# A change to a kernel

A Trainium2 kernel in Tile. Each change is traced through the code before it is run; then its result is given, and at the end why.

## The inputs

The reference program's inputs, by name, type and shape:

~~~text
x: float32 [4, 256, 256]
ctx_1024: float32 [4, 4096, 256]
mask_BxS2_bk0: bool [4, 4096]
L0_xattn_Wq_w: float32 [1024, 256]
L0_xattn_Wq_b: float32 [1024]
L0_xattn_out_w: float32 [256, 1024]
L0_xattn_out_b: float32 [256]
L0_attn_pos: float32 [511, 1, 256]
L0_attn_in_proj_weight: float32 [768, 256]
L0_attn_in_proj_bias: float32 [768]
L0_attn_pos_proj_weight: float32 [256, 256]
L0_attn_pos_proj_bias: float32 [256]
L0_attn_out_proj_weight: float32 [256, 256]
L0_attn_out_proj_bias: float32 [256]
L0_attn_r_w_bias: float32 [16, 16]
L0_attn_r_r_bias: float32 [16, 16]
L0_ffn_g_shared: float32 [256]
L0_ffn_W1_s: float32 [2, 256, 1024]
L0_ffn_b1_s: float32 [2, 1024]
L0_ffn_W2_s: float32 [2, 1024, 256]
L0_ffn_b2_s: float32 [2, 256]
L0_ffn_g_routed: float32 [256]
L0_ffn_W1_r: float32 [8, 256, 1024]
L0_ffn_b1_r: float32 [8, 1024]
L0_ffn_W2_r: float32 [8, 1024, 256]
L0_ffn_b2_r: float32 [8, 256]
L0_ffn_centroids: float32 [256, 8]
L1_xattn_Wq: float32 [256, 256]
L1_xattn_bq: float32 [256]
L1_xattn_Wkv: float32 [256, 512]
L1_xattn_bkv: float32 [512]
L1_xattn_Wo: float32 [256, 256]
L1_xattn_bo: float32 [256]
L1_attn_Wq: float32 [256, 256]
L1_attn_bq: float32 [256]
L1_attn_Wk: float32 [256, 256]
L1_attn_bk: float32 [256]
L1_attn_Wv: float32 [256, 256]
L1_attn_bv: float32 [256]
L1_attn_Wo: float32 [256, 256]
L1_attn_bo: float32 [256]
L1_attn_W1: float32 [256, 1024]
L1_attn_b1: float32 [1024]
L1_attn_W2: float32 [1024, 256]
L1_attn_b2: float32 [256]
L1_attn_g1: float32 [256]
L1_attn_beta1: float32 [256]
L1_attn_g2: float32 [256]
L1_attn_beta2: float32 [256]
L1_ffn_Wq: float32 [256, 256]
L1_ffn_bq: float32 [256]
L1_ffn_Wk: float32 [256, 256]
L1_ffn_bk: float32 [256]
L1_ffn_Wv: float32 [256, 256]
L1_ffn_bv: float32 [256]
L1_ffn_Wo: float32 [256, 256]
L1_ffn_bo: float32 [256]
L1_ffn_g1: float32 [256]
L1_ffn_be1: float32 [256]
L1_ffn_g2: float32 [256]
L1_ffn_be2: float32 [256]
L1_ffn_Wg: float32 [256, 8]
L1_ffn_bg: float32 [8]
L1_ffn_We: float32 [8, 256, 256]
L1_ffn_bexp: float32 [8, 256]
~~~

## The kernel

This version passes the check below. Parts that the changes do not touch are left out, as marked.

~~~python
from contextlib import ExitStack
import numpy as np
import concourse.bacc as bacc
import concourse.bass as bass
import concourse.tile as tile
from concourse import mybir
from concourse.bass_utils import run_bass_kernel_spmd
from concourse.masks import make_identity
F32 = mybir.dt.float32
U8 = mybir.dt.uint8
I32 = mybir.dt.int32
AF = mybir.ActivationFunctionType
ALU = mybir.AluOpType
AX = mybir.AxisListType
P = 128
B = 4
S = 256
NT = B * S
TT = NT // P
D = 256
DC = D // P
NK = 4096
H = 16
HD = D // H
G = 4
SLAB = 512
NS = NK // SLAB
KC = NK // P
FF = 1024
FC = FF // P
NE = 8
SLOT_TILES = (2 * NT + NE * (P - 1)) // P
EPS = 1e-5
EPS_RMS = float(np.finfo(np.float32).eps)
MASKED = -1e30
UNITS = 4
UNIT_MASK = (HD, 0)
UNIT_MAX = (HD + 1, 1)
VW = HD + 1
VC = 4
COLS = [
# ... lines 42 to 47 left out
ROWS = [
    ("x0_ob", D), ("a0_ob", D), ("x1_ob", D), ("a1_ob", D), ("a1_b2", D), ("f1_ob", D), ("f1_bg", NE),
]
CONSTS = [("pick", 4), ("heads", 8), ("before", NE * NE), ("below", P), ("bounds", NE), ("tiles", SLOT_TILES)]
def _at(table):
    out, n = {}, 0
    for name, width in table:
        out[name] = slice(n, n + width)
        n += width
    return out, n
COL_AT, N_COLS = _at(COLS)
ROW_AT, N_ROWS = _at(ROWS)
CONST_AT, N_CONSTS = _at(CONSTS)
class Net:
    def __init__(self, ctx, tc, a, out):
        self.tc, self.nc, self.a, self.out = tc, tc.nc, a, out
        nc = tc.nc
        pool = lambda name, bufs, **kw: ctx.enter_context(tc.tile_pool(name=name, bufs=bufs, **kw))
# ... lines 66 to 71 left out
        self.ident = self.const.tile([P, P], F32, name="ident")
        make_identity(nc, self.ident)
        self.cols = self.const.tile([P, N_COLS], F32, name="cols")
        self.consts = self.const.tile([P, N_CONSTS], F32, name="consts")
        nc.sync.dma_start(self.cols, a["cols"])
        nc.sync.dma_start(self.consts, a["consts"])
        self.ones = self.const.tile([1, P], F32, name="ones")
        nc.vector.memset(self.ones, 1.0)
        self.all_ones = self.const.tile([P, P], F32, name="all_ones")
        nc.vector.memset(self.all_ones, 1.0)
    def block(self, ctx, name, sc=(2, 2), mm=3):
        psum = bass.MemoryType.PSUM
        new = lambda n, bufs, **kw: ctx.enter_context(
            self.tc.tile_pool(name=f"{name}_{n}", bufs=bufs, reuse_waits="tile", **kw)
        )
        self.ps_sc = new("ps_sc", sc[0], space=psum)
        self.sc_banks = sc[1]
        self.ps_mm = new("ps_mm", mm, space=psum)
        self.ps_o = new("ps_o", 1, space=psum)
        self.act = new("sb", 1)
        return self.act
    def col(self, name, i=0):
        at = COL_AT[name].start + i
        return self.cols[:, at : at + 1]
    def row(self, name):
        at = ROW_AT[name]
        n = at.stop - at.start
        return self.load(self.act, name, [1, n], self.a["rows"][:, at])
    def konst(self, name):
        return self.consts[:, CONST_AT[name]]
    def name(self, what):
        self.n += 1
        return f"{what}_{self.n}"
    def mm_tile(self, what="mm"):
        return self.ps_mm.tile([P, 512], F32, tag="mm", name=self.name(what))
    def sc_tile(self, what="sc"):
        return self.ps_sc.tile([P, self.sc_banks, 512], F32, tag="sc", name=self.name(what))
    def load(self, pool, name, shape, src, tag=None, bufs=None):
        t = pool.tile(shape, F32, tag=tag or name, name=self.name(name), bufs=bufs)
        self.nc.sync.dma_start(t, src)
        return t
    def load_w(self, pool, name, tag=None, bufs=None):
        src = self.a[name]
        k, n = src.shape
        return self.load(pool, name, [P, k // P, n], src.rearrange("(k p) n -> p k n", p=P), tag, bufs)
    def evacuate(self, dst, src, bias=None):
        self.turn ^= 1
        if self.turn:
            if bias is None:
                self.nc.vector.tensor_copy(dst, src)
            else:
                self.nc.vector.tensor_scalar(dst, src, bias, None, ALU.add)
        elif bias is None:
            self.nc.scalar.copy(dst, src)
        else:
            self.nc.scalar.activation(dst, src, AF.Identity, bias=bias)
    def contract(self, out, pairs, bias=None):
        nc = self.nc
        if bias is not None:
            pairs = [*pairs, (self.ones[:, : out.shape[0]], bias)]
        for i, (w, m) in enumerate(pairs):
            nc.tensor.matmul(out, w, m, start=i == 0, stop=i == len(pairs) - 1)
    def rsqrt_parts(self, v, eps):
        nc = self.nc
        shape = [P, v.shape[1]]
        new = lambda i, dtype=F32: self.small.tile(shape, dtype, tag=f"rs{i}", name=self.name(f"rs{i}"), bufs=3)
# ... lines 138 to 150 left out
    def rsqrt(self, v, eps):
        *_, r = self.rsqrt_parts(v, eps)
        return r
    def twice_normed(self, x, z, zn):
        nc = self.nc
        small = lambda what, shape: self.small.tile(shape, F32, tag=what, name=self.name(what))
# ... lines 157 to 178 left out
    def normed(self, x, out, tiles=range(TT)):
        nc = self.nc
        n = len(tiles)
        stats = self.small.tile([P, n, 6], F32, tag="bn", name=self.name("bn"))
        mv = self.small.tile([P, n, 2], F32, tag="mv", name=self.name("mv"))
# ... lines 184 to 186 left out
        rstd = self.rsqrt(mv[:, :, 1], EPS)
        for k, i in enumerate(tiles):
            nc.vector.tensor_scalar(
                out[:, i, :], x[:, i, :], mv[:, k, 0:1], rstd[:, k : k + 1], ALU.subtract, ALU.mult
            )
        return out
    def tokens(self, what, pool=None, bufs=None):
        return (pool or self.act).tile([P, TT, D], F32, tag=what, name=self.name(what), bufs=bufs)
    def transposed(self, src, what, scale=None, shift=None, pool=None):
        nc = self.nc
        out = (pool or self.act).tile([P, DC, NT], F32, tag=what, name=self.name(what))
# ... lines 198 to 212 left out
    def top2(self, score, logit, pool=None):
# ... lines 214 to 217 left out
        more, same = (pool.tile(shape, F32, tag=f"top{i}", name=self.name(f"top{i}")) for i in range(2))
# ... lines 219 to 221 left out
        before = self.konst("before").unsqueeze(1).to_broadcast([P, n, NE * NE])
        nc.vector.tensor_tensor(more, other(logit), own(logit), ALU.is_gt)
        nc.vector.tensor_tensor(same, other(score), own(score), ALU.is_equal)
        step = pool.tile([P, n, NE * NE], F32, tag="top2", name=self.name("top2"))
# ... lines 226 to 228 left out
        rank = pool.tile([P, n, NE], F32, tag="rank", name=self.name("rank"))
# ... lines 230 to 232 left out
    def halves(self, dsts, ps, bias, m, scalar_only=False):
        nc = self.nc
        for half, dst in enumerate(dsts):
            b, own = self.col(bias, 2 * m + half), self.col("half", half)
            if half and not scalar_only:
                nc.vector.tensor_scalar(dst, ps, own, b, ALU.mult, ALU.add)
            else:
                nc.scalar.activation(dst, ps, AF.Identity, bias=b, scale=own)
    def output_row(self, w, value_bias, bias):
        ps = self.mm_tile("ob")
        pairs = [(self.col(value_bias, u), w[:, u, :]) for u in range(UNITS)]
        row = self.row(bias)
        self.contract(ps[0:1, :D], [*pairs, (self.ones[:, :1], row)])
        self.nc.scalar.copy(row, ps[0:1, :D])
        return row
    def negated_maxima(self, pool):
        out = []
        for half in range(2):
            out.append(pool.tile([P, S // P, P], F32, tag=f"negm{half}", name=self.name("negm")))
            self.nc.gpsimd.memset(out[half], 0.0)
        return out
    def turned(self, ps, src):
        for t in range(S // P):
            self.nc.tensor.transpose(ps[:, t * P : (t + 1) * P], src[:, t, :], self.ident)
        return ps[:, :S]
    def sums(self, pool, acc, o):
# ... lines 259 to 264 left out
        rec = pool.tile([P, S // P, 4], F32, tag="rec", name=self.name("rec"), bufs=2)
        nc.vector.reciprocal(rec, ps.rearrange("p (t j) -> p t j", j=4))
        wide = pool.tile([P, S // P, P], F32, tag="wide", name=self.name("wide"), bufs=2)
# ... lines 268 to 270 left out
        return wide
    def project_out(self, ctx, w, row, i, into, first=0):
        ps = self.mm_tile("po")
        self.contract(ps[:, :D], [(ctx[:, u, i * P : (i + 1) * P], w[:, u, :]) for u in range(UNITS)], row)
        into(first + i, ps[:, :D])
    def l0_xattn(self, x):
        nc, a = self.nc, self.a
        with ExitStack() as ctx:
# ... lines 279 to 282 left out
            qT = pool.tile([P, 8, NT], F32, name="x0_qT")
# ... lines 284 to 293 left out
            for b in range(B):
                prod = self.sc_tile("gram")
                for n in range(4):
                    t = pool.tile([P, 8, D + 1], F32, tag="ctx", name=self.name("ctx"), bufs=3)
# ... lines 298 to 301 left out
                    for c in range(8):
                        for m in range(DC):
                            nc.tensor.matmul(
                                prod[:, m, : D + 1],
                                t[:, c, m * P : (m + 1) * P],
                                t[:, c, :],
                                start=n == 0 and c == 0,
                                stop=n == 3 and c == 7,
                            )
                gram = pool.tile([P, DC, D + 1], F32, tag="gram", name=self.name("gram"), bufs=2)
                nc.vector.tensor_copy(gram, prod[:, :, : D + 1])
                gw = pool.tile([P, DC, 1024], F32, tag="gw", name=self.name("gw"), bufs=2)
# ... lines 314 to 319 left out
                sums = pool.tile([1, 2, 1024], F32, tag="sums", name=self.name("sums"), bufs=2)
# ... lines 321 to 328 left out
                kv = pool.tile([P, 8, P], F32, tag="kv", name=self.name("kv"), bufs=2)
# ... lines 330 to 342 left out
                for i in range(2 * b, 2 * b + 2):
# ... lines 344 to 351 left out
                    e = pool.tile([P, 2, 512], F32, tag="e", name=self.name("e"), bufs=2)
                    eh = e.rearrange(heads, d=64)
                    mx = self.small.tile([P, H], F32, tag="x0m", name=self.name("x0m"))
# ... lines 355 to 357 left out
                    sm = self.small.tile([P, H], F32, tag="x0s", name=self.name("x0s"))
# ... lines 359 to 361 left out
                    eT = pool.tile([P, 8, P], F32, tag="eT", name=self.name("eT"), bufs=2)
# ... lines 363 to 371 left out
    def l0_attn(self, x):
        nc, a = self.nc, self.a
        with ExitStack() as ctx:
# ... lines 375 to 379 left out
            bias = pool.tile([P, 4 * D], F32, name="a0_bias")
            nc.sync.dma_start(bias, a["a0_bias"].partition_broadcast(P))
            nc.vector.tensor_add(bias[:, :D], bias[:, :D], bias[:, 3 * D :])
            qrb = pool.tile([P, DC], F32, name="a0_qrb")
            nc.vector.tensor_add(qrb, self.cols[:, COL_AT["a0_qb"]], self.cols[:, COL_AT["a0_rr"]])
            NR = 2 * B - 1
            enc = pool.tile([P, DC, 8, NR], F32, name="a0_enc")
            pT = pool.tile([P, DC, NR], F32, name="a0_posT")
# ... lines 388 to 399 left out
            qrT = pool.tile([P, DC, NT], F32, name="a0_qrT")
# ... lines 401 to 406 left out
            qkv = pool.tile([P, TT, 3 * D], F32, name="a0_qkv")
            bd = pool.tile([P, TT, DC, 8 * NR], F32, name="a0_bd")
# ... lines 409 to 426 left out
            for half in range(2):
                own = qkv.rearrange("p (t f) n -> p t f n", f=2)[:, :, half, :]
                sc = pool.tile([P, B, H, B], F32, tag="sc0", name=self.name("sc0"), bufs=2)
                for t in range(B):
                    prod = pool.tile([P, B, D], F32, tag="prod", name=self.name("prod"), bufs=2)
# ... lines 432 to 440 left out
                m = self.small.tile([P, B * H], F32, tag="m0", name=self.name("m0"))
# ... lines 442 to 447 left out
                for t in range(B):
                    prod = pool.tile([P, B, D], F32, tag="prod", name=self.name("prod"), bufs=2)
# ... lines 450 to 466 left out
    def place(self, pool, kept, chosen, gates):
# ... lines 468 to 470 left out
        def new(shape, dtype=F32, into=pool):
            n[0] += 1
            return into.tile(shape, dtype, name=self.name(f"place{n[0]}"))
# ... lines 474 to 490 left out
        tiles, base, end = new([P, NE]), new([P, NE]), new([P, NE])
# ... lines 492 to 499 left out
        slots = new([P, 2, TT], mybir.dt.uint32, into=kept)
        shares = new([P, 2, TT], into=kept)
        wide = lambda t: t.unsqueeze(2).to_broadcast([P, TT, NE])
        for side, (shift, pick) in enumerate(((-2.0 * SLOT_TILES * P, ALU.min), (1.0, ALU.max))):
            at, best, own = new([P, TT, NE]), new([P, TT]), new([P, TT])
            nc.vector.scalar_tensor_tensor(at, pos, shift, chosen, op0=add, op1=mul)
# ... lines 506 to 514 left out
            past, self.konst("tiles").unsqueeze(2).to_broadcast(every), end.unsqueeze(1).to_broadcast(every), ALU.is_ge
        )
        expert = new([P, SLOT_TILES])
        nc.vector.tensor_reduce(expert, past, AX.X, add)
        nc.vector.tensor_scalar(expert, expert, float(NE - 1), None, ALU.min)
        nc.vector.tensor_tensor(
            past, expert.unsqueeze(2).to_broadcast(every), self.konst("tiles")[:, :NE].unsqueeze(1).to_broadcast(every),
# ... lines 522 to 527 left out
        part = pool.tile(each, F32, tag="h", name=self.name("part"), bufs=2)
        first = self.cols[:, COL_AT["f0_b1"]][:, : NE * FC].rearrange("p (e f) -> p f e", f=FC)
        nc.gpsimd.tensor_tensor(
            part, past.unsqueeze(2).to_broadcast(each), first.unsqueeze(1).to_broadcast(each), mul
        )
        bias = new([P, SLOT_TILES, FC], into=kept)
        nc.vector.tensor_reduce(bias, part, AX.X, add)
        return slots, shares, where, bias
    def l0_ffn(self, x):
        nc, a = self.nc, self.a
        with ExitStack() as ctx:
# ... lines 539 to 543 left out
            zero = pool.tile([P, D], F32, name="f0_zero")
# ... lines 545 to 548 left out
            gates = pool.tile([P, TT, NE + 2], F32, name="f0_gates")
            nc.gpsimd.memset(gates, 1.0)
            chosen = pool.tile([P, TT, NE], F32, name="f0_chosen")
            u = self.normed(x, self.tokens("xn"))
            w1_all, w2_all = (pool.tile([P, NE, DC * FF], F32, name=f"f0_w{n}_all") for n in (1, 2))
            with self.tc.tile_pool(name="f0_shared", bufs=1, reuse_waits="tile") as first:
                weights = {}
                def shared_weights(e):
                    weights[e] = (
                        self.load(first, "w1", [P, DC, FF], a["f0_W1_s"][e].rearrange("(k p) n -> p k n", p=P)),
                        self.load(first, "w2", [P, FC, D], a["f0_W2_s"][e].rearrange("(k p) n -> p k n", p=P)),
                    )
                shared_weights(0)
                uT = self.transposed(u, "xT", pool=first)
                score = first.tile([P, TT, NE], F32, name="f0_score")
                ps = self.mm_tile("cs")
# ... lines 565 to 568 left out
                logit = first.tile([P, TT, NE], F32, name="f0_logit")
# ... lines 570 to 572 left out
                nc.vector.reciprocal(score, score)
                nc.vector.tensor_copy(chosen, self.top2(score, logit, first))
                total = self.small.tile([P, TT], F32, tag="total", name=self.name("total"))
                nc.vector.tensor_reduce(total, score, AX.X, ALU.add)
# ... lines 577 to 579 left out
                ms = self.small.tile([P, TT], F32, tag="ms", name=self.name("ms"))
                for i in range(TT):
                    sq = first.tile([P, D], F32, tag="sq", name=self.name("sq"), bufs=2)
# ... lines 583 to 586 left out
                for i in range(TT):
                    nc.gpsimd.tensor_add(x[:, i, :], x[:, i, :], u[:, i, :])
                    nc.vector.tensor_scalar(u[:, i, :], u[:, i, :], r[:, i : i + 1], None, ALU.mult)
                sT = self.transposed(u, "xT", "f0_gs", pool=first)
                slots, shares, where, bias = self.place(first, pool, chosen, gates[:, :, :NE])
                for side in range(2):
                    for i in range(TT):
# ... lines 594 to 597 left out
                for i in range(TT):
                    ps = self.mm_tile("gT")
                    nc.tensor.transpose(ps[: NE + 2, :P], gates[:, i, :], self.ident)
                    gT = self.small.tile([NE + 2, P], F32, tag="gT", name=self.name("gT"))
# ... lines 602 to 605 left out
                for e in range(2):
# ... lines 607 to 619 left out
                    for n in range(4):
                        cols = slice(n * 256, (n + 1) * 256)
                        h = first.tile([P, FC, 256], F32, tag="h", name=self.name("h"), bufs=2)
# ... lines 623 to 633 left out
            tiles = ctx.enter_context(self.tc.tile_pool(name="f0_tiles", bufs=1, reuse_waits="tile"))
            w1_all, w2_all = (w.rearrange("p e n -> p (e n)") for w in (w1_all, w2_all))
            at, rT, hs, hT = {}, {}, {}, {}
            def take(t):
                src = tiles.tile([P, D], F32, tag="row", name=self.name("row"), bufs=4)
                nc.sync.dma_start(src, rows[t * P : (t + 1) * P, :])
                return src
            def turn_rows(t, src):
                ps = self.ps_o.tile([P, 512], F32, tag="o", name=self.name("rT"))
                for k in range(DC):
                    nc.tensor.transpose(ps[:, k * P : (k + 1) * P], src[:, k * P : (k + 1) * P], self.ident)
                rT[t] = tiles.tile([P, DC, P], F32, tag="rT", name=self.name("rT"), bufs=2)
                for k in range(DC):
                    nc.vector.tensor_scalar(
                        rT[t][:, k, :], ps[:, k * P : (k + 1) * P], self.col("f0_gr", k), None, ALU.mult
                    )
            def first_layer(t):
                at[t] = nc.tensor.value_load(where[0:1, t : t + 1], min_val=0, max_val=(NE - 1) * DC * FF)
                hs[t] = tiles.tile([P, FF], F32, tag="hs", name=self.name("hs"), bufs=2)
                for n in range(2):
                    sc = self.sc_tile("h")[:, 0, :]
                    self.contract(sc, [(rT[t][:, k, :], w1_all[:, bass.ds(at[t] + k * FF + n * 512, 512)]) for k in range(DC)])
                    if n:
                        nc.scalar.copy(hs[t][:, n * 512 :], sc)
                    else:
                        nc.vector.tensor_copy(hs[t][:, :512], sc)
            def turn_hidden(t):
                hT[t] = tiles.tile([P, FC, P], F32, tag="hT", name=self.name("hT"), bufs=2)
                for n in range(2):
                    ps = self.mm_tile("hT")
                    for q in range(4):
                        f = 4 * n + q
                        nc.tensor.transpose(ps[:, q * P : (q + 1) * P], hs[t][:, f * P : (f + 1) * P], self.ident)
                    for q in range(4):
                        f = 4 * n + q
                        nc.scalar.activation(
                            hT[t][:, f, :], ps[:, q * P : (q + 1) * P], AF.Gelu, bias=bias[:, t, f : f + 1]
                        )
            def second_layer(t):
                ps = self.mm_tile("ro")
                self.contract(ps[:, :D], [(hT[t][:, f, :], w2_all[:, bass.ds(at[t] + f * D, D)]) for f in range(FC)])
                y = tiles.tile([P, D], F32, tag="y", name=self.name("y"), bufs=2)
                nc.vector.tensor_copy(y, ps[:, :D])
                nc.sync.dma_start(results[t * P : (t + 1) * P, :], y)
# ... lines 678 to 691 left out
            for i in range(TT):
                for side in range(2):
                    y = tiles.tile([P, D], F32, tag="back", name=self.name("back"), bufs=4)
# ... lines 695 to 702 left out
    def l1_xattn(self, x, next_norms):
        nc, a = self.nc, self.a
        UN = B * UNITS
        STEPS = KC // 2
        ALL = UN * STEPS
        AHEAD = STEPS + 2
        HALF = NK // 2
        with ExitStack() as ctx:
# ... lines 711 to 713 left out
            masked = pool.tile([P, B * KC], U8, name="x1_masked")
            nc.sync.dma_start(masked, a["mask"])
            added = pool.tile([P, B * KC], F32, name="x1_added")
# ... lines 717 to 720 left out
            q = pool.tile([P, B, UNITS, S], F32, name="x1_q")
            negm = self.negated_maxima(pool)
            with self.tc.tile_pool(name="x1_in", bufs=1, reuse_waits="tile") as first:
                wq = self.load_w(first, "x1_wq")
                xn = self.normed(x, self.tokens("xn", first))
                xT = self.transposed(xn, "xT", pool=first)
                for m in range(DC):
                    for n in range(2):
# ... lines 729 to 735 left out
            main = ctx.enter_context(self.tc.tile_pool(name="x1_main", bufs=1, reuse_waits="tile"))
            kT, v, mx, qm, slabs = {}, {}, {}, {}, {}
            def columns(out, w, m, start):
                for j in range(4):
                    own = slice(32 * j, 32 * j + 32)
                    nc.tensor.matmul(out[own], w[:, own], m, start=start, stop=not start, tile_position=(0, 32 * j))
            def fetch(n):
                if n < len(loads):
                    b, s = loads[n][1], loads[n][-1]
                    t = main.tile([P, DC, SLAB], F32, tag="slab", name=self.name("slab"), bufs=3)
                    nc.sync.dma_start(
                        t, a["ctxT"][b, :, s * SLAB : (s + 1) * SLAB].rearrange("(k p) n -> p k n", p=P)
                    )
                    slabs[loads[n]] = t
            def bank(step, what):
                if step < -AHEAD:
                    return self.mm_tile(what)
                return self.ps_o.tile([P, 512], F32, tag="f", name=self.name(what))
            def project_k(step, b, m, s, k):
                slab = slabs["k", b, m, s]
                part, at = s // 4, s % 4 * SLAB
                if at == 0 and k == 0:
                    for half in range(2):
                        kT[b, 2 * m + half, part] = main.tile([P, HALF], F32, tag="kT", name=self.name("kT"), bufs=10)
# ... lines 760 to 764 left out
                if k == 1:
                    self.halves([t[:, at : at + SLAB] for t in own], ps, "x1_bk", m, scalar_only=True)
                    rows = away[b : b + 1, s * SLAB : (s + 1) * SLAB].partition_broadcast(4)
                    for half, t in enumerate(own):
                        nc.sync.dma_start(
                            t[UNIT_MASK[half] : P : 32, at : at + SLAB], rows.rearrange("j o n -> j (o n)")
                        )
            def project_v(step, b, s, c):
                slab = slabs["v", b, s]
                if c == 0:
                    v[b, s] = t = main.tile([P, VC * H * VW + 32 - VW], F32, tag="v", name=self.name("v"), bufs=10)
# ... lines 776 to 782 left out
                if c % 2:
                    dst = v[b, s][:, (c - 1) * H * VW : (c + 1) * H * VW].rearrange("p (h w) -> p h w", w=VW)
                    nc.scalar.copy(dst[:, :, :HD], ps.rearrange("p (h d) -> p h d", d=HD))
            loads, between, held = [], {}, [None]
            for b in range(B):
                work = [("k", b, 0, s) for s in range(NS)] + [("k", b, 1, s) for s in range(NS // 2)]
                work += [("v", b, s) for s in range(NS)]
                work += [("k", b, 1, s) for s in range(NS // 2, NS)]
                step = b * UNITS * STEPS - AHEAD - 24
                for item in work:
                    for i in range(2 if item[0] == "k" else VC):
                        between[step] = (item, i, len(loads))
                        step += 1
                    loads.append(item)
            def fill(step):
                if step in between:
                    item, i, n = between[step]
                    if i == 0:
                        fetch(n + 2)
                    (project_k if item[0] == "k" else project_v)(step, *item[1:], i)
            def close_maxima(un):
                b, u = divmod(un, UNITS)
                half = u % 2
                nm = negm[half]
                at = nm.rearrange("p t (j c) -> p t j c", c=32)[:, :, :, UNIT_MAX[half]]
                nc.vector.tensor_reduce(at, mx.pop(un), AX.X, ALU.max, negate=True)
            def turn_maxima(un):
                b, u = divmod(un, UNITS)
                qm[un] = main.tile([P, S], F32, tag="qm", name=self.name("qm"), bufs=2)
                nc.vector.tensor_add(qm[un], self.turned(self.mm_tile("nm"), negm[u % 2]), q[:, b, u, :])
            def into(i, ps):
                nc.vector.tensor_add(x[:, i, :], ps, x[:, i, :])
            def scores(un, k, j, c, into):
                b, u = divmod(un, UNITS)
                rows = slice(32 * j, 32 * j + 32)
                at = (2 * k + c) * P
                nc.tensor.matmul(
                    into[:, c * S : (c + 1) * S],
                    kT[b, u, at // HALF][rows, at % HALF : at % HALF + P],
                    qm[un][rows, :],
                    start=True,
                    stop=True,
                )
            def bounds(un, k, j, into):
                b, u = divmod(un, UNITS)
                rows = slice(32 * j, 32 * j + 32)
                t, part = k % 2, k // 2
                at = part * SLAB
                nc.tensor.matmul(
                    into,
                    q[rows, b, u, t * P : (t + 1) * P],
                    kT[b, u, at // HALF][rows, at % HALF : at % HALF + SLAB],
                    start=True,
                    stop=True,
                )
            def rows(t, on, ahead, probs):
# ... lines 839 to 841 left out
                sc_bank, mm_bank = lambda: self.sc_tile()[:, 0, :], lambda: self.mm_tile("mx")
                sc = {j: turn(i, sc_bank, mm_bank) for i, j in enumerate(on)}
                bd = {j: turn(i, mm_bank, sc_bank) for i, j in enumerate(ahead)}
                for j in sc:
                    scores(un, k, j, 0, sc[j])
# ... lines 847 to 850 left out
                for j in sc:
                    probs[j] = main.tile([P, 512], F32, tag="probs", name=self.name("probs"), bufs=8)
                    nc.scalar.activation(probs[j], sc[j], AF.Exp, scale=0.25)
                for j in bd:
                    if un2 not in mx:
                        mx[un2] = main.tile([P, S // P, 4, NS], F32, tag="mx", name=self.name("mx"), bufs=2)
                    nc.vector.tensor_reduce(mx[un2][:, k2 % 2, j, k2 // 2 : k2 // 2 + 1], bd[j], AX.X, ALU.max)
            def weigh(t, probs, acc):
                un, k = divmod(t, STEPS)
                b, u = divmod(un, UNITS)
                for c in range(2):
                    chunk = 2 * k + c
                    for j in range(4):
                        at = (chunk % VC * H + 8 * (u // 2) + 4 * (u % 2) + j) * VW
                        nc.tensor.matmul(
                            acc[32 * j : 32 * j + 32, :S],
                            v[b, chunk // VC][:, at : at + 32],
                            probs[j][:, c * S : (c + 1) * S],
                            start=k == 0 and c == 0,
                            stop=k == STEPS - 1 and c == 1,
                            tile_position=(0, 32 * j),
                        )
            with self.tc.manual_schedule():
# ... lines 874 to 878 left out
                for t in range(-AHEAD, ALL + 2):
                    probs, o = {}, None
                    on, ahead = 0 <= t < ALL, t + AHEAD < ALL
                    if on and ahead:
                        rows(t, (0, 1), (2, 3), probs)
                    elif on:
# ... lines 885 to 887 left out
                    if last:
                        if (t - 1) % STEPS == 0:
                            acc = self.ps_o.tile([P, 512], F32, tag="o", name=self.name("acc"))
                        weigh(t - 1, last, acc)
                        if t % STEPS == 0:
                            o = main.tile([P, S], F32, tag="osb", name=self.name("osb"), bufs=2)
                            nc.scalar.copy(o, acc[:, :S])
                    if on and ahead:
                        rows(t, (2, 3), (0, 1), probs)
                    fill(t)
                    un, k = divmod(t + AHEAD, STEPS)
                    if k == STEPS - 1 and un < UN:
                        close_maxima(un)
                    if k == 0 and 0 < un <= UN:
                        turn_maxima(un - 1)
                    if rec is not None:
                        b, u = divmod(rec[0], UNITS)
                        nc.vector.tensor_mul(q[:, b, u, :], rec[1], self.turned(self.mm_tile("rec"), rec[2]))
                        rec = None
                        if u == UNITS - 1:
                            for i in range(S // P):
                                self.project_out(q[:, b], wo, ob, i, into, 2 * b)
                        if b == 0 and u == UNITS - 1:
                            norm = self.twice_normed(x[:, : S // P, :], *next_norms)
                    elif norm is not None:
                        norm = norm if next(norm, None) else None
                    if o is not None:
                        rec = (t // STEPS - 1, o, self.sums(main, acc, o))
                    last = probs
        return x
    def l1_self(self, x, out, first):
        nc, a = self.nc, self.a
        NB = S // P
        with ExitStack() as ctx:
            pool = self.block(ctx, "l1", sc=(2, 1), mm=2)
            def tile(tag, shape, bufs):
                return pool.tile(shape, F32, tag=tag, name=self.name(tag), bufs=bufs)
# ... lines 925 to 930 left out
            we = pool.tile([P, DC, NE, D], F32, name="f1_we")
# ... lines 932 to 934 left out
            affine = pool.tile([P, 4, D], F32, name="f1_affine")
            nc.sync.dma_start(affine.rearrange("p a d -> p (a d)"), a["f1_affine"].partition_broadcast(P))
            negm = self.negated_maxima(pool)
            def bank(what):
                return self.ps_o.tile([P, 512], F32, tag="piece", name=self.name(what), bufs=2)
            own = lambda b: x[:, NB * b : NB * (b + 1), :]
            q, k, v, att, zs, rows = {}, {}, {}, {}, {}, {}
            def root(var):
                parts = self.rsqrt_parts(var, EPS)
                yield 0.0, 0.8, 0.0
                next(parts)
                yield 0.0, 1.4, 0.0
                return next(parts)
            def moments(src):
                stats = pool.tile([P, NB, 6], F32, tag="st", name=self.name("st"), bufs=3)
                mv = pool.tile([P, NB, 2], F32, tag="mo", name=self.name("mo"), bufs=3)
                for t in range(NB):
                    nc.vector.bn_stats(stats[:, t, :], src[:, t, :])
                    nc.vector.bn_aggr(mv[:, t, :], stats[:, t, :])
                r = yield from root(mv[:, :, 1])
                return mv, r
            def apply(src, mv, r, dst):
                for t in range(NB):
                    nc.vector.tensor_scalar(
                        dst[:, t, :], src[:, t, :], mv[:, t, 0:1], r[:, t : t + 1], ALU.subtract, ALU.mult
                    )
            def turn(src, scale=None, shift=None):
# ... lines 962 to 975 left out
                return dst
            def values(key, w, xT):
                v[key] = t = tile("v", [P, NB, H, 32], 3)
                nc.gpsimd.memset(t[:, :, :, HD:], 0.0)
                nc.gpsimd.memset(t[:, :, :, HD : HD + 1], 1.0)
                ps = bank("v")
                for i in range(NB):
                    self.contract(ps[:, i * D : (i + 1) * D], [(xT[:, c, i * P : (i + 1) * P], w[:, c, :]) for c in range(DC)])
                nc.scalar.copy(t[:, :, :, :HD], ps.rearrange("p (i h d) -> p i h d", i=NB, d=HD))
            def heads(w, xT, m, ps):
                self.contract(ps, [(w[:, c, m * P : (m + 1) * P], xT[:, c, :]) for c in range(DC)])
            def rotated(dst, ws, biases, xT, m, one):
                ps = bank("ro")
                for i, w in enumerate(ws):
                    heads(w, xT, m, ps[:, i * S : (i + 1) * S])
                for half in range(2):
                    u = 2 * m + half
                    ts = []
                    for i, bias in enumerate(biases):
                        t = tile(f"ro{i}", [P, S], 2)
                        nc.vector.scalar_tensor_tensor(
# ... lines 997 to 1001 left out
                    nc.gpsimd.tensor_add(dst[:, u, :], *ts)
            def projected(key, wo, row):
                ps = bank("po")
                for t in range(NB):
                    pairs = [(att[key][:, u, t * P : (t + 1) * P], wo[:, u, :]) for u in range(UNITS)]
                    self.contract(ps[:, t * D : (t + 1) * D], pairs, row)
                return ps
            flat = lambda t: t.rearrange("p t d -> p (t d)")
            def before_first(b):
                if b == 0:
                    zs[0, b], zn = first
                else:
                    z = zs[0, b] = tile("z", [P, NB, D], 5)
                    zn = tile("n", [P, NB, D], 3)
                    yield from self.twice_normed(own(b), z, zn)
                    yield 0.0, 0.8, 6.0
                zT = turn(zn, "a1_g1", "a1_be1")
                yield 0.5, 0.0, 2.0
                q[0, b], k[0, b] = (tile(n, [P, UNITS, S], 3) for n in "qk")
                for m in range(DC):
                    rotated(q[0, b], (wq1, wqs1), ("a1_bq", "a1_bqs"), zT, m, False)
                    yield 1.8, 2.0, 0.0
                    rotated(k[0, b], (wk1, wks1), ("a1_bk", "a1_bks"), zT, m, True)
                    yield 1.8, 2.0, 0.0
                values((0, b), wv1, zT)
                yield 1.8, 0.0, 4.0
            def after_first(b):
                if b == 0:
                    rows[0] = self.output_row(wo1, "a1_bv", "a1_ob")
                    yield 1.8, 0.0, 1.0
                ps = projected((0, b), wo1, rows[0])
                y = tile("y", [P, NB, D], 2)
                nc.vector.tensor_add(flat(y), ps, flat(zs.pop((0, b))))
                nc.gpsimd.tensor_add(flat(own(b)), flat(y), flat(own(b)))
                yield 4.4, 0.7, 0.0
                mv, r = yield from moments(y)
                yn = tile("n", [P, NB, D], 3)
                apply(y, mv, r, yn)
                yield 0.0, 1.5, 6.0
                yT = turn(yn, "a1_g2", "a1_be2")
                yield 0.5, 0.0, 2.0
                h = tile("h", [P, FC, S], 1)
                for f in range(0, FC, 2):
                    ps = bank("h1")
                    for i in range(2):
                        part = ps[:, i * S : (i + 1) * S]
                        self.contract(part, [(w1[:, c, (f + i) * P : (f + i + 1) * P], yT[:, c, :]) for c in range(DC)])
                    for i in range(2):
                        nc.scalar.activation(
                            h[:, f + i, :], ps[:, i * S : (i + 1) * S], AF.Relu, bias=self.col("a1_b1", f + i)
                        )
                    yield 1.8, 0.0, 0.0 if f + 2 < FC else 2.0
                ps = bank("h2")
                for t in range(NB):
                    self.contract(
                        ps[:, t * D : (t + 1) * D], [(h[:, f, t * P : (t + 1) * P], w2[:, f, :]) for f in range(FC)], b2
                    )
                    if t + 1 < NB:
                        yield 3.9, 0.0, 0.0
                nc.vector.tensor_add(flat(own(b)), ps, flat(own(b)))
                yield 3.9, 0.7, 0.0
                z = zs[1, b] = tile("z", [P, NB, D], 5)
                mv, r = yield from moments(own(b))
                apply(own(b), mv, r, z)
                yield 0.0, 1.5, 6.0
                zT = turn(z)
                yield 0.5, 0.0, 2.0
                q[1, b], k[1, b] = (tile(n, [P, UNITS, S], 3) for n in "qk")
                for w, bias, dst in ((wq2, "f1_bq", q[1, b]), (wk2, "f1_bk", k[1, b])):
                    ps = bank("ph")
                    for m in range(DC):
                        heads(w, zT, m, ps[:, m * S : (m + 1) * S])
                    for m in range(DC):
                        self.halves([dst[:, 2 * m + i, :] for i in range(2)], ps[:, m * S : (m + 1) * S], bias, m)
                    yield 1.8, 0.8, 0.0
                values((1, b), wv2, zT)
                yield 1.8, 0.0, 2.0
            def after_second(b):
# ... lines 1080 to 1086 left out
                def affine_norm(src, n, residual, dst):
                    mv, r = yield from moments(src)
                    nc.gpsimd.tensor_tensor(residual, residual, both(n + 1), ALU.add)
                    apply(src, mv, r, src)
                    yield 0.0, 1.5, 0.0
                    nc.vector.tensor_tensor(src, src, both(n), ALU.mult)
                    nc.gpsimd.tensor_tensor(dst, src, residual, ALU.add)
# ... lines 1094 to 1119 left out
                def pair(n, new):
                    t, e = n % NB, n // NB * 2
                    ps = new("we")
                    w = we[:, :, e : e + 2, :].rearrange("p c e n -> p c (e n)")
                    self.contract(ps, [(yT[:, c, t * P : (t + 1) * P], w[:, c, :]) for c in range(DC)])
                    return ps
                early = []
                if b == B - 1:
                    sc_bank = lambda what: self.sc_tile(what)[:, 0, :]
                    early = [pair(n, new) for n, new in enumerate((sc_bank, sc_bank, self.mm_tile, self.mm_tile))]
                ps = bank("gT")
                for t in range(NB):
                    nc.tensor.transpose(ps[:NE, t * P : (t + 1) * P], gates[:, t, :], self.ident)
                gT = pool.tile([NE, S], F32, tag="gT2", name=self.name("gT"), bufs=1)
# ... lines 1134 to 1159 left out
                yield 0.0, 0.7, 0.0
            now, tasks = [0.0], []
            def begin(work, key):
                tasks.append([work, now[0], key])
            def piece(task):
                try:
                    work, vector, lag = next(task[0])
                    now[0] += work
                    task[1] = now[0] + lag
                    return work, vector
                except StopIteration:
                    tasks.remove(task)
                    return 0.0, 0.0
            def between(time):
                work = vector = 0.0
                while work < time and vector < 2.0:
                    ready = [t for t in tasks[:3] if t[1] <= now[0]]
                    if not ready:
                        break
                    took = piece(ready[0])
                    work, vector = work + took[0], vector + took[1]
            def through(key):
                while any(t[2] == key for t in tasks):
                    at = next(i for i, t in enumerate(tasks) if t[2] == key)
                    ready = [t for t in tasks[: at + 1] if t[1] <= now[0]]
                    if ready:
                        piece(ready[0])
                    else:
                        now[0] = min(t[1] for t in tasks[: at + 1])
            UN = 2 * B * UNITS
            where = lambda i: ((i // (B * UNITS), i // UNITS % B), i % UNITS)
            qm, probs, accs, os, recs = {}, {}, {}, {}, {}
            def quad(i, low):
                on = (0, 1) if low else (2, 3)
                others = (2, 3) if low else (0, 1)
                i2 = i + 2
                sc = {j: self.sc_tile()[:, 0, :] for j in on} if 0 <= i < UN else {}
                bd = {j: self.mm_tile("mx") for j in others} if i2 < UN else {}
                on_rows = lambda j: slice(32 * j, 32 * j + 32)
                for c in range(NB):
                    for j in sc:
                        key, u = where(i)
                        nc.tensor.matmul(
                            sc[j][:, c * S : (c + 1) * S], k[key][on_rows(j), u, c * P : (c + 1) * P], qm[i][on_rows(j), :],
                            start=True, stop=True,
                        )
                    for j in bd:
                        key, u = where(i2)
                        nc.tensor.matmul(
                            bd[j][:, c * S : (c + 1) * S], q[key][on_rows(j), u, c * P : (c + 1) * P], k[key][on_rows(j), u, :],
                            start=True, stop=True,
                        )
                for j in sc:
                    probs[i, j] = tile("probs", [P, 512], 8)
                    nc.scalar.activation(probs[i, j], sc[j], AF.Exp, scale=0.25)
                for j in bd:
                    nc.vector.tensor_reduce(
                        negm[i2 % 2][:, :, 32 * j + UNIT_MAX[i2 % 2]],
                        bd[j].rearrange("p (t s) -> p t s", s=S), AX.X, ALU.max, negate=True,
                    )
                now[0] += 1.07
            def weigh(i):
                key, u = where(i)
                acc = accs[i] = self.ps_o.tile([P, 512], F32, tag="o", name=self.name("acc"))
                for c in range(NB):
                    for j in range(4):
                        nc.tensor.matmul(
                            acc[32 * j : 32 * j + 32, :S],
                            v[key][:, c, 4 * u + j, :],
                            probs.pop((i, j)) [:, c * S : (c + 1) * S] if c == NB - 1 else probs[i, j][:, c * S : (c + 1) * S],
                            start=c == 0,
                            stop=c == NB - 1,
                            tile_position=(0, 32 * j),
                        )
                os[i] = tile("osb", [P, S], 3)
                nc.scalar.copy(os[i], acc[:, :S])
                now[0] += 1.0
            with self.tc.manual_schedule():
                for b in range(B):
                    begin(before_first(b), ("first", b))
                through(("first", 0))
                for i in range(-2, UN + 4):
                    if i + 2 < UN:
                        (side, b), u = where(i + 2)
                        if u == 0:
                            through(("first", b) if side == 0 else ("mid", b))
                    quad(i, True)
                    ps = self.ps_o.tile([P, 512], F32, tag="f", name=self.name("nm"))
# ... lines 1248 to 1251 left out
                    if 0 <= i + 1 < UN:
                        key, u = where(i + 1)
                        qm[i + 1] = tile("qm", [P, S], 2)
                        nc.vector.tensor_add(qm[i + 1], maxima, q[key][:, u, :])
                    if 0 <= i - 3 < UN:
                        key, u = where(i - 3)
                        if u == 0:
                            att[key] = tile("att", [P, UNITS, S], 2)
                        nc.vector.tensor_mul(att[key][:, u, :], os.pop(i - 3), shares)
                    if 0 <= i - 2 < UN:
                        recs[i - 2] = self.sums(pool, accs.pop(i - 2), os[i - 2])
                    now[0] += 1.0
                    if 0 <= i - 3 < UN:
                        (side, b), u = where(i - 3)
                        if u == UNITS - 1:
                            begin(after_first(b) if side == 0 else after_second(b), ("mid" if side == 0 else "last", b))
                            tasks[-1][1] += 1.0
                    between(3.5)
                    quad(i, False)
                    if 0 <= i - 1 < UN:
                        weigh(i - 1)
                    between(3.5)
                while tasks:
                    through(tasks[0][2])
BLOCKS = ["l0_xattn", "l0_attn", "l0_ffn"]
def build(tc, a, out):
    nc = tc.nc
    with ExitStack() as ctx:
        net = Net(ctx, tc, a, out)
        x = net.tokens("x", net.res)
        tiled = lambda ap: ap.rearrange("(t p) d -> p t d", p=P)
# ... lines 1283 to 1285 left out
        early = ctx.enter_context(tc.tile_pool(name="early", bufs=1))
        first = [early.tile([P, S // P, D], F32, name=n) for n in ("z_first", "zn_first")]
        net.l1_xattn(x, first)
        net.l1_self(x, tiled(out), first)
def _heads_rows(w):
    out = np.zeros((H, 32, w.shape[1]), w.dtype)
    out[:, :HD] = w.reshape(H, HD, w.shape[1])
    return out.reshape(H * 32, w.shape[1])
def _heads_col(b):
    out = np.zeros((H, 32), b.dtype)
    out[:, :HD] = b.reshape(H, HD)
    return out.reshape(G, P).T
def _pairs(w):
    return w.reshape(*w.shape[:-1], -1, 2)[..., ::-1].reshape(w.shape)
def _col(b):
    return b.reshape(-1, P).T
def _constants():
    out = np.zeros((P, N_CONSTS), np.float32)
    at = lambda name: out[:, CONST_AT[name]]
    p = np.arange(P)
    at("pick")[32 * np.arange(4) + HD, np.arange(4)] = 1.0
    at("heads")[p, p // HD] = 1.0
    e = np.arange(NE * NE)
    at("before")[:, e % NE < e // NE] = 1.0
    at("below")[:] = p[:, None] < p[None, :]
    at("bounds")[:] = P * np.arange(NE)
    at("tiles")[:] = np.arange(SLOT_TILES)
    return out
# ... lines 1314 to 1326 left out
def _unit_cols(w):
    order = [8 * m + 4 * half + j for m in range(DC) for j in range(4) for half in range(2)]
    return w.reshape(w.shape[0], H, HD)[:, order].reshape(w.shape)
def _unit_col(b, one=None):
    out = np.zeros((UNITS, 4, 32), np.float32)
    for u in range(UNITS):
        low = HD * (u % 2)
        out[u, :, low : low + HD] = b.reshape(UNITS, 4, HD)[u]
        if one is not None:
            out[u, :, one[u % 2]] = 1.0
    return out.reshape(UNITS, P).T
def _halves():
    out = np.zeros((4, 2, HD, 2), np.float32)
    out[:, 0, :, 0] = out[:, 1, :, 1] = 1.0
    return out.reshape(P, 2)
# ... lines 1342 to 1400 left out
def kernel(**inputs):
    nc = bacc.Bacc("TRN2", target_bir_lowering=False, num_devices=1)
    arrays, a = {}, {}
    for name, v in _arrays({k: np.asarray(v) for k, v in inputs.items()}).items():
        v = np.ascontiguousarray(v)
        arrays[f"in_{name}"] = v
        a[name] = nc.dram_tensor(f"in_{name}", v.shape, mybir.dt.from_np(v.dtype), kind="ExternalInput").ap()
    out = nc.dram_tensor("out_x", (NT, D), F32, kind="ExternalOutput").ap()
    with tile.TileContext(nc) as tc:
        build(tc, a, out)
    r = run_bass_kernel_spmd(nc, [arrays], core_ids=[0])
    return r.results[0]["out_x"].reshape(B, S, D)
~~~

## The check

Each version is built for the chip and then run in the instruction-level simulator with its race detector on. The run must end, and the outputs must be finite and agree with the reference within bounds. A version can fail by a data race, a semaphore race, a deadlock, NaN or inf, wrong values, a read of memory that it has not written, or a refusal by the build. The simulator fills memory that was never written with NaN and refuses most reads of bytes that still belong to an earlier tile. Tile gives a tile its slot at its first write; tiles of one tag take their slots in the order in which the code first writes them, while other ready work may be reordered; a deadlock over slots is found when the kernel is built. The race detector takes semaphore waits and drains, with what follows from them, as order. Queue order serves between TensorE's matmuls and transposes, except in the row-tile case below; on another engine it does not order a compute instruction's write after an earlier compute instruction's read, whatever the distance. It also counts as data races, when nothing orders them, two engines on one PSUM bank and 32-partition quadrant, reads included; two matmuls from different row tiles of one tiling mode into one bank and quadrant; and two Pool instructions in which different Q7 cores both read or both write the same 16 partitions, the cores being counted from each operand's start partition. A wait on an engine's compute instruction covers its earlier compute instructions. Most reads of SBUF or PSUM bytes last written under another tensor's name are refused, padding included.

## Change 1, to the kernel above

~~~diff
--- before.py
+++ after.py
@@ -1172,7 +1172,7 @@
                     return 0.0, 0.0
             def between(time):
                 work = vector = 0.0
-                while work < time and vector < 2.0:
+                while work < time and vector < 3.0:
                     ready = [t for t in tasks[:3] if t[1] <= now[0]]
                     if not ready:
                         break
@@ -1180,12 +1180,11 @@
                     work, vector = work + took[0], vector + took[1]
             def through(key):
                 while any(t[2] == key for t in tasks):
-                    at = next(i for i, t in enumerate(tasks) if t[2] == key)
-                    ready = [t for t in tasks[: at + 1] if t[1] <= now[0]]
+                    ready = [t for t in tasks[:3] if t[1] <= now[0]]
                     if ready:
-                        piece(ready[0])
+                        piece(next((t for t in ready if t[2] == key), ready[0]))
                     else:
-                        now[0] = min(t[1] for t in tasks[: at + 1])
+                        now[0] = min(t[1] for t in tasks[:3])
             UN = 2 * B * UNITS
             where = lambda i: ((i // (B * UNITS), i // UNITS % B), i % UNITS)
             qm, probs, accs, os, recs = {}, {}, {}, {}, {}
@@ -1266,11 +1265,11 @@
                         if u == UNITS - 1:
                             begin(after_first(b) if side == 0 else after_second(b), ("mid" if side == 0 else "last", b))
                             tasks[-1][1] += 1.0
-                    between(3.5)
+                    between(5.0)
                     quad(i, False)
                     if 0 <= i - 1 < UN:
                         weigh(i - 1)
-                    between(3.5)
+                    between(5.0)
                 while tasks:
                     through(tasks[0][2])
 BLOCKS = ["l0_xattn", "l0_attn", "l0_ffn"]
~~~

### Trace

1. Hunks in order.
 - `between`: the vector limit goes from 2.0 to 3.0. It decides how many pieces are emitted per call, and so the program order of all tags of `l1_self` (q, k, v with 3 slots, z 5, n 3, ro0/ro1 2, `piece` banks 2).
 - `through`: candidates change from `tasks[: at + 1]` to `tasks[:3]`. The keyed task goes first if ready, otherwise `ready[0]`. The clock jumps to the minimum over the first three.
 - The two `between(3.5)` calls become `between(5.0)`. No shape, index, operand or tile declaration changes.

2. Does `through` terminate? Each pass either runs a piece, which ends after finitely many yields, or moves `now[0]` to a task's time, making it ready. A key outside the first three moves forward as earlier tasks are removed. `while any(t[2] == key for t in tasks)` therefore ends, and the Python loop does not hang.

3. Are data still produced before their readers are emitted? At `u == 0` the loop calls `through(("first", b) ...)`, which still runs that task to the end. Inside a task the order is unchanged. `begin(after_first(b))` still follows the unit's last `att` write. Missing producers are not a fault here; what remains is slots, because the block sits under `manual_schedule()` and emission order is queue order.

4. Slot budget of `values`: `v[key] = t = tile("v", [P, NB, H, 32], 3)`. Keys (0,0), (0,1), (0,2) take the three slots. Key (0,3) must wait for the last reader of v[0,0], which is `weigh(3)`, emitted at i = 4 (`weigh(i - 1)`), after `quad(4, False)`. The question is when task f3 now emits `values`.

5. Clock, by hand. `through(("first", 0))`: f0 does its turn (`yield 0.5, 0.0, 2.0`), now 0.5, f0 due 2.5. The old code would only jump the clock. The new code runs f1 and f2 through their norms up to `yield 0.0, 0.8, 6.0`, due 6.5. (The pieces of `twice_normed` are left out; zero work and no lag are assumed for their yields.) Then now = 2.5, four rotated pieces bring 9.7, and values brings 11.5 with f0 due 15.5. The turn of f1 gives 12.0 (due 14), that of f2 12.5 (due 14.5). The clock jumps to 14, f1's first rotated piece gives 15.8, and f0 is removed. Tasks are f1, f2, f3.

6. i = -2: quad 16.87, +1.0 = 17.87. One `between` now takes two rotated pieces (vector 2.0 < 3.0, then 4.0): f1's k0 and q1, 21.47. Quad 22.54; then f1's k1, its values and f2's q0 (work 5.4), 27.94. i = -1: quad and +1.0 give 30.01; f2's k0 and q1, with f1 removed between them, 33.61. Quad 34.68; f2's k1 and values, 38.28, then the first norm piece(s) of f3, up to vector 3.0.

7. i = 0: the first `between` is at 40.35, the second at 41.42. f3 alone is ready and finishes its norm in one of them, if the unseen pieces total roughly 4 to 8 of vector. It is due at 46.35 or 47.42. i = 1: calls at 43.49 and (with `weigh(0)`) 45.56, nothing ready. i = 2: 46.63, +1.0 = 47.63, so f3's turn runs, 48.13, due 50.13. Quad 49.20, `weigh(1)` 50.20: f3's q0 and k0 are emitted. i = 3: first `between` q1 and k1, second `between` values. If the norm ended already in i = -1, values comes one call earlier, in the first `between` of i = 3.

8. Does the q slot of (0,3) block? Its first writer is `nc.gpsimd.tensor_add(dst[:, u, :], *ts)` at the end of i = 2. The last readers of q[0,0] are the bounds of unit 3 in `quad(1, ...)` and the qm add of i = 2, both emitted earlier. It closes on that estimate.

9. The k slot of (0,3): first write at the end of i = 2, last readers of k[0,0] the scores of unit 3 in both quads of i = 3. Pool waits. Both ro sets are then full, so VectorE stops at the next `scalar_tensor_tensor`, in the first `between` of i = 3. TensorE, however, can put q1 and k1 into two `piece` banks and go on: the quad(3, True) maxima were reduced before VectorE stopped, so the mm banks are free. `quad(3, False)` runs its scores, k[0,0] is released and Pool proceeds. This wait resolves, though narrowly.

10. The v slot, in the second `between` of i = 3. Pool's `nc.gpsimd.memset(t[:, :, :, HD:], 0.0)` must wait for `weigh(3)`. In the same tile, `nc.scalar.copy(t[:, :, :, :HD], ...)` cannot write before the slot is given, so ScalarE stops there; the Trainium skill's PSUM page gives the ScalarE queue as strict FIFO.

11. Can TensorE still reach `weigh(3)`? The block is opened with `sc=(2, 1)`: two sc slots. At i = 4, `quad(4, True)` takes both, and their release needs `nc.scalar.activation(probs[i, j], sc[j], AF.Exp, scale=0.25)`, queued on ScalarE behind the stopped copy. `quad(4, False)` takes two more sc tiles, so its first score matmul waits. `weigh(3)` is emitted after it on TensorE, where matmuls stay in program order. The ring is: v slot ← weigh(3) ← quad(4, False) ← exp of quad(4, True) ← copy into v ← v slot.

12. Would one call later matter? If values fell in the first `between` of i = 4, the exps of quad(4, True) would already stand ahead of the copy, `quad(4, False)` would get its sc slots, and `weigh(3)` would run. So the margin is one `between` call, and it depends on the unseen norm pieces. A norm ending only in i = 1 would escape this ring. An earlier end tightens it.

13. Why the earlier version keeps clear: with limit 2.0 one rotated piece (vector 2.0) ends a call, and `through` does not advance f1 and f2 before the loop. f3's values then fall after i = 4.

14. Other places: `z` has 5 slots against three early z's plus later ones. `n` has 3, for at most three tasks in flight, each freed in its own task. No ordering is removed for races, since semaphores follow from the traced accesses.

15. Weighing: nothing points to wrong values or a race. The fourth `v` tile is most likely requested one iteration before the matmuls that free its slot, with ScalarE and TensorE caught between. The forecast is a deadlock over slots, probably found at build. The doubt lies in the left-out piece costs of `twice_normed`.

Verdict before the run: it deadlocks (chance of passing: 14 in 100).

### Result

The version deadlocked.

~~~text
DeadlockException: Deadlock detected!
Tile v_4419_17603 (needed by I-17611, InstTensorCopy from kernel.py::984) is waiting for a slot of tag 'v' of pool 'l1_sb' (bufs=3); all of that tag's slots are held by v_4250_17056, v_4283_17164, v_4313_17260.
Tile sc_4431_17644 (needed by I-17648, InstMatmult from kernel.py::1201) is waiting for a slot of tag 'sc' of pool 'l1_ps_sc' (bufs=2); all of that tag's slots are held by sc_4421_17612, sc_4422_17613.
If the tiles on a line above must be live at the same time, raise bufs= for their tag or give some of them another tag.
  line 1408, in kernel: with tile.TileContext(nc) as tc:
~~~

## Trying a fix

Steps 4, 10 and 11 found this fault. `v_4419_17603` is the fourth `v` tile. Its scalar copy, I-17611, stands before the exps that free `sc_4421` and `sc_4422`, so I-17648 and the later `weigh(3)` wait. A repair can emit those values later; a fourth slot costs space.

~~~diff
--- before.py
+++ after.py
@@ -1235,5 +1235,5 @@
                 now[0] += 1.0
             with self.tc.manual_schedule():
-                for b in range(B):
+                for b in range(B - 1):
                     begin(before_first(b), ("first", b))
                 through(("first", 0))
@@ -1243,4 +1243,6 @@
                         if u == 0:
                             through(("first", b) if side == 0 else ("mid", b))
+                    if i == UNITS - 2:
+                        begin(before_first(B - 1), ("first", B - 1))
                     quad(i, True)
                     ps = self.ps_o.tile([P, 512], F32, tag="f", name=self.name("nm"))
~~~

The last batch starts at i = 2. Its norm lag of 6.0 and turn lag of 2.0 put rotations at about i = 4 and values at about i = 5, after `weigh(3)`, and before `through` demands the batch at i = 10. Space is unchanged. The risk is later: wider `through` and `between` may interleave the mid or last tasks over `h`, `piece` or unseen single-slot tags. That keeps the odds moderate. Chance of passing: 62 in 100.

The patched version passed the check.

The run confirms that beginning batch 3 at i = 2 clears the deadlock; the patched version was not run on a chip. The patch cures the fault and keeps the wider limits and the new `through`. It gives up the overlap of batch 3's norm with the calls before i = 2. The two hunks work as one. The `i = 4` and `i = 5` of the forecast rest on left-out piece costs. A fourth `v` slot is another place to mend, if space allows.

## Why change 1 failed

The rule, from the message and the code: under `manual_schedule()` a tile that waits for a slot also stops its writer's queue, so the reader that frees the slot must not depend on work behind that writer. Before the change, the lower vector limit and a `through` confined to `tasks[: at + 1]` kept batch 3's `values` late enough.

On a chip. The build stops while the instructions are being ordered, so no program exists and nothing reaches a chip.

The trace in hindsight. Steps 4, 10 and 11 decided it, and they hold.

One step is false in a detail. Step 7 says of i = 1 "nothing ready", but batch 2's task is due at 38.28 + 4.0 = 42.28, so the call at 43.49 finds it ready and ends it; no work or vector is added, and the later clock values stand.

Steps 5 to 7 rest on guessed piece costs of `twice_normed`, so the exact call stays likely. Step 13's timing of the earlier version is an estimate. The message lists no `q` or `k` wait, which agrees with steps 8 and 9. The patched version, which begins batch 3 later, agrees with the direction of step 12, but its exact margin of one call was not tested.

To carry over. When a change lets tasks run further ahead in a manually scheduled kernel, count each tag's tiles against the emission point of the reader that frees the oldest slot, and check which queue the waiting writer would block on the way to that reader.
